# A change to a kernel

A Trainium2 kernel in Tile for eight cores. Each change is traced through the code before it is run; then its result is given, and at the end why.

## The inputs

From the reference program:

~~~python
kernel_name = 'mk_sandwich_d1_jaxref_r8_8caa69'
~~~

The reference program's inputs, by name, type and shape, before any split over the cores:

~~~text
L0_attn_x: bfloat16 [16, 256, 128]
L0_attn_fw_in_w: bfloat16 [512, 128]
L0_attn_fw_conv_w: bfloat16 [256, 1, 4]
L0_attn_fw_conv_b: bfloat16 [256]
L0_attn_fw_xproj_w: bfloat16 [40, 256]
L0_attn_fw_dt_w: bfloat16 [256, 8]
L0_attn_fw_dt_b: bfloat16 [256]
L0_attn_fw_Alog: bfloat16 [256, 16]
L0_attn_fw_Dp: bfloat16 [256]
L0_attn_fw_out_w: bfloat16 [128, 256]
L0_attn_bw_in_w: bfloat16 [512, 128]
L0_attn_bw_conv_w: bfloat16 [256, 1, 4]
L0_attn_bw_conv_b: bfloat16 [256]
L0_attn_bw_xproj_w: bfloat16 [40, 256]
L0_attn_bw_dt_w: bfloat16 [256, 8]
L0_attn_bw_dt_b: bfloat16 [256]
L0_attn_bw_Alog: bfloat16 [256, 16]
L0_attn_bw_Dp: bfloat16 [256]
L0_attn_bw_out_w: bfloat16 [128, 256]
L0_attn_proj_w: bfloat16 [128, 256]
L0_attn_proj_b: bfloat16 [128]
L0_attn_ln_w: bfloat16 [128]
L0_attn_ln_b: bfloat16 [128]
L0_ffn_w1_w: bfloat16 [512, 128]
L0_ffn_w1_s: bfloat16 [512]
L0_ffn_w2_w: bfloat16 [512, 128]
L0_ffn_w2_s: bfloat16 [512]
L0_ffn_h1_w: bfloat16 [512, 512]
L0_ffn_h1_s: bfloat16 [512]
L0_ffn_h2_w: bfloat16 [512, 512]
L0_ffn_h2_s: bfloat16 [512]
L0_ffn_w3_w: bfloat16 [128, 512]
L0_ffn_w3_s: bfloat16 [128]
~~~

## The kernel

This version passes the check below. Lines that stand in the diff are not repeated here, as marked.

~~~python
import numpy as np
import concourse.bass as bass
from concourse import mybir
AF = mybir.ActivationFunctionType
ALU = mybir.AluOpType
BF = mybir.dt.bfloat16
F32 = mybir.dt.float32
EPS = 1e-5
def input_shard_spec():
    return {"L0_attn_x": (("core_a", "core_b", "hbm"), None, None)}
def kernel(tc, ins, outs):
    from contextlib import ExitStack
    with ExitStack() as es:
        es.enter_context(tc.manual_schedule(engines={mybir.EngineType.Activation, mybir.EngineType.DVE, mybir.EngineType.Pool, mybir.EngineType.PE}))
        body(tc, ins, outs, es)
def body(tc, ins, outs, es):
    nc = tc.nc
    out = outs[0]
    V, S, G, T = nc.vector, nc.scalar, nc.gpsimd, nc.tensor
    A = lambda k: ins["L0_attn_" + k]
    W = lambda k: ins["L0_ffn_" + k]
    DIRS = ("fw", "bw")
    cp = es.enter_context(tc.sbuf_pool(name="cst", bufs=1))
    wp = es.enter_context(tc.sbuf_pool(name="wrk", bufs=2))
    pp = es.enter_context(tc.psum_pool(name="ps", bufs=2))
    dp = es.enter_context(tc.tile_pool(name="dr", bufs=1, space=bass.MemoryType.DRAM))
    def ct(shape, dt, name):
        return cp.tile(shape, dt, name=name)
    x = ct([128, 2, 2, 128], BF, "x")
    ident = ct([128, 128], BF, "ident")
    inw, convw, cvec, alog, xpw, dtw, outw = {}, {}, {}, {}, {}, {}, {}
    for d in DIRS:
        inw[d] = ct([128, 4, 128], BF, "inw" + d)
        convw[d] = ct([128, 2, 4], BF, "convw" + d)
        cvec[d] = ct([128, 3, 2], BF, "cvec" + d)
        xpw[d] = ct([40, 256], BF, "xpw" + d)
        dtw[d] = ct([128, 2, 8], BF, "dtw" + d)
        alog[d] = ct([128, 2, 16], BF, "alog" + d)
        outw[d] = ct([128, 256], BF, "outw" + d)
    def ld(eng, dst, src):
        eng.dma_start(out=dst, in_=src)
    def load(d, what, eng=None):
        eng = eng or nc.sync
        if what == "convw":
            ld(eng, convw[d][:], A(d + "_conv_w")[:, :, :].rearrange("(h p) o k -> p h (o k)", p=128))
        elif what == "inw":
            ld(eng, inw[d][:], A(d + "_in_w")[:, :].rearrange("(b p) i -> p b i", p=128))
        elif what == "alog":
            ld(eng, alog[d][:], A(d + "_Alog")[:, :].rearrange("(h p) n -> p h n", p=128))
        elif what == "xpw":
            ld(eng, xpw[d][:], A(d + "_xproj_w")[:, :])
        elif what == "dtw":
            ld(eng, dtw[d][:], A(d + "_dt_w")[:, :].rearrange("(h p) r -> p h r", p=128))
        else:
            for j, nm in enumerate(("_conv_b", "_dt_b", "_Dp")):
                ld(eng, cvec[d][:, j, :], A(d + nm)[:].rearrange("(h p) -> p h", p=128))
    spm = tc.manual_schedule(engines={mybir.EngineType.SP})
    spm.__enter__()
    load("fw", "convw", nc.scalar)
    load("fw", "inw", nc.scalar)
    ld(nc.sync, x[:, 0], A("x")[0, :, :].rearrange("(p t) d -> p t d", t=2))
    ld(nc.sync, x[:, 1], A("x")[1, :, :].rearrange("(t p) d -> p t d", t=2))
    load("fw", "alog")
    load("fw", "xpw")
    load("fw", "dtw")
    load("fw", "cvec")
    load("bw", "convw")
    load("bw", "inw")
    load("bw", "xpw")
    load("bw", "dtw")
    load("bw", "cvec")
    load("bw", "alog")
    one = ct([128, 1], F32, "one")
    junk = ct([128, 1], F32, "junk")
    wz = ct([128, 256], F32, "wz")
    mhalf = ct([128, 4], F32, "mhalf")
    ones1 = ct([1, 128], BF, "ones1")
    xT = ct([128, 2, 262], BF, "xT")
    Ebw = ct([128, 4, 128, 16], BF, "Ebw")
# ... lines 80 to 87 stand in the diff
    V.memset(xT[:, :, 0:3], 0.0)
    V.memset(xT[:, :, 259:262], 0.0)
    V.memset(ones1[:], 1.0)
    V.memset(Ebw[:, 0], 0.0)
    wzb = wz[:].bitcast(BF)
    S.activation(junk[:], one[:], AF.Exp)
    G.memset(ident[:], 0.0)
    G.affine_select(out=ident[:], in_=ident[:], compare_op=ALU.not_equal, fill=1.0, base=0,
                    pattern=[[-1, 128]], channel_multiplier=1)
    G.tensor_copy(mask[:], ident[:].unsqueeze(2).broadcast_to([128, 128, 4]))
    for a in dA:
        G.memset(a[:, :, 0:1], 0.0)
    def warm(k, n=512, tag="y"):
        for _ in range(k):
            pj = pp.tile([128, 512], F32, name="pj", tag=tag)
            T.matmul(pj[:, :n], lhsT=wzb[:, :128], rhs=wzb[:, :n], start=True, stop=True)
    def rstd_of(mv, k, nm):
        ve = wp.tile([128, k], F32, name="ve", tag="ve")
        V.tensor_scalar_add(ve[:], mv[:, :, 1], EPS)
        rs = wp.tile([128, k], F32, name="rs", tag="rs" + nm)
        G.tensor_tensor(rs[:], ve[:], mhalf[:, :k], ALU.pow)
        return rs
    def stats(srcs, nm):
        k = len(srcs)
        mv = wp.tile([128, k, 2], F32, name="mv", tag="mv" + nm)
        for i, s_ in enumerate(srcs):
            st = wp.tile([128, 6], F32, name="st", tag="st", bufs=4)
            V.bn_stats(st[:], s_)
            V.bn_aggr(mv[:, i, :], st[:])
        return mv, rstd_of(mv, k, nm)
    def tok(s, t):
        return slice(t, 256, 2) if s == 0 else slice(t * 128, (t + 1) * 128)
    cvf, negA, WK, WZ, xpT, WcT, dks = {}, {}, {}, {}, {}, {}, {}
    def prep_a(d):
        na = ct([128, 2, 16], F32, "na" + d)
        S.activation(na[:], alog[d][:], AF.Exp)
        negA[d] = ct([128, 2, 16], F32, "negA" + d)
        G.tensor_scalar(negA[d][:], na[:], -1.0, 0.0, ALU.mult, ALU.add)
    def prep_c(d):
        cvf[d] = ct([128, 3, 2], F32, "cvf" + d)
        G.tensor_copy(cvf[d][:], cvec[d][:])
    def prep_dk(d, h, eng):
        dk = wp.tile([128, 4, 128], BF, name="dk", tag="dk")
        eng.tensor_tensor(dk[:], ident[:].unsqueeze(1).broadcast_to([128, 4, 128]),
                          convw[d][:, h, :].unsqueeze(2).broadcast_to([128, 4, 128]), ALU.mult)
        dks[d, h] = dk
    def prep_w(d, h, evac, tag):
        if d not in WK:
            WK[d] = ct([128, 2, 4, 128], BF, "WK" + d)
# ... lines 137 to 159 stand in the diff
        evac(WZ[d][:], pz[:])
    u, zs, delta, Cb, duT = {}, {}, {}, {}, {}
    def conv(d, h, tag):
        pu = pp.tile([128, 2, 256], F32, name="pu", tag=tag)
        for k in range(4):
            o = k if d == "fw" else 6 - k
            T.matmul(pu[:], lhsT=WK[d][:, h, k, :], rhs=xT[:, :, o:o + 256], start=(k == 0), stop=(k == 3))
        return pu
    def usilu(d, h, pu):
        u[d, h] = ct([128, 2, 256], BF, f"u{d}{h}")
        S.activation(u[d, h][:], pu[:], AF.Silu, bias=cvf[d][:, 0, h:h + 1])
    def zproj(d, h, tag):
        pz = pp.tile([128, 2, 256], F32, name="pzp", tag=tag)
        T.matmul(pz[:], lhsT=WZ[d][:, h, :], rhs=xT[:, :, 3:259], start=True, stop=True)
        return pz
    def zsilu(d, h, pz):
        zs[d, h] = ct([128, 2, 256], BF, f"zs{d}{h}")
        S.activation(zs[d, h][:], pz[:], AF.Silu)
    def bproj(d, tag):
        pb = pp.tile([128, 4, 16], F32, name="pb", tag=tag)
        for i in range(4):
            s, t = divmod(i, 2)
            for h in range(2):
                T.matmul(pb[:, i, :], lhsT=u[d, h][:, s, t * 128:(t + 1) * 128], rhs=xpT[d][:, h, 8:24], start=(h == 0), stop=(h == 1))
        bt = ct([128, 4, 16], BF, "bt" + d)
        V.tensor_copy(bt[:], pb[:])
        return bt
    def cproj(d, evac):
        pc = pp.tile([128, 512], F32, name="pC", tag="m")
        for h in range(2):
            T.matmul(pc[:16, :], lhsT=xpT[d][:, h, 24:40], rhs=u[d, h][:], start=(h == 0), stop=(h == 1))
        cs = ct([16, 512], BF, "cs" + d)
        evac(cs[:], pc[:16, :])
        cd = dp.tile([16, 512], BF, name="cd" + d)
        nc.sync.dma_start(out=cd[:], in_=cs[:])
        Cb[d] = ct([128, 16, 512], BF, "Cb" + d)
        return cd
    def cload(d, cd, q):
        nc.sync.dma_start(out=Cb[d][:, q * 4:q * 4 + 4, :], in_=cd[q * 4:q * 4 + 4, :].unsqueeze(0).broadcast_to([128, 4, 512]))
    def ediag(bt):
        ed = Ed[:]
        nc.sync.dma_start(out=bass.AP(ed.tensor, ed.offset, [[2064, 128], [128 * 2048, 4], [1, 16]]), in_=bt[:])
    def dproj(d, h, tag):
        pd = pp.tile([128, 512], F32, name="pd", tag=tag)
        for h2 in range(2):
            T.matmul(pd[:], lhsT=WcT[d][:, h2, h * 128:(h + 1) * 128], rhs=u[d, h2][:], start=(h2 == 0), stop=(h2 == 1))
        return pd
# ... lines 207 to 216 stand in the diff
        duT[d, h] = ct([128, 4, 128], BF, f"duT{d}{h}")
        evac(duT[d, h][:], pt[:])
    DpD = {}
    def prep_dp(d):
        DpD[d] = ct([128, 2, 128], BF, "DpD" + d)
        for h in range(2):
            G.tensor_scalar(DpD[d][:, h, :], ident[:], cvf[d][:, 2, h:h + 1], 0.0, ALU.mult, ALU.add)
    def table(f):
        S.activation(junk[:], one[:], f)
    VC, SC = V.tensor_copy, S.copy
    warm(6)
    prep_dk("fw", 0, G)
    prep_dk("fw", 1, V)
    ms = [stats([x[:, s, t, :] for t in range(2)], "l1") for s in range(2)]
    prep_a("fw")
    prep_w("fw", 0, SC, "dbu")
    prep_w("fw", 1, SC, "dbu")
    table(AF.Silu)
    prep_c("fw")
    pus = [pp.tile([128, 2, 256], F32, name="pu", tag="dbu") for h in range(2)]
    def ln1(s):
        mv, rs = ms[s]
        pT = pp.tile([128, 2, 128], BF, name="pT", tag="m")
        for t in range(2):
            xn = wp.tile([128, 128], BF, name="xn", tag="xn", bufs=4)
            V.tensor_scalar(xn[:], x[:, s, t, :], mv[:, t, 0:1], rs[:, t:t + 1], ALU.subtract, ALU.mult)
            T.transpose(pT[:, t, :], xn[:], ident[:])
        for t in range(1 if s == 0 else 0):
            VC(xT[:, s, 3:259].rearrange("i (p t) -> i t p", t=2), pT[:])
        if s == 1:
            VC(xT[:, s, 3:259], pT[:].rearrange("i t p -> i (t p)"))
    def conv_s(d, s):
        for h in range(2):
            for k in range(4):
# ... lines 251 to 264 stand in the diff
    prep_dk("bw", 1, G)
    prep_c("bw")
# ... lines 267 to 277 stand in the diff
    for i in range(4):
        nc.sync.dma_start(out=Ed2[i], in_=Ebw[:, 0, :64, :].rearrange("p l n -> p (l n)"))
    cdf = cproj("fw", VC)
    cload("fw", cdf, 0)
# ... lines 282 to 297 stand in the diff
    projw = ct([128, 256], BF, "projw")
    ld(nc.sync, projw[:], A("proj_w")[:, :])
    projb = ct([1, 128], BF, "projb")
    ld(nc.sync, projb[:], A("proj_b")[:].unsqueeze(0))
    lnwb = ct([128, 2, 128], BF, "lnwb")
    ld(nc.sync, lnwb[:, 0, :], A("ln_w")[:].unsqueeze(0).broadcast_to([128, 128]))
    ld(nc.sync, lnwb[:, 1, :], A("ln_b")[:].unsqueeze(0).broadcast_to([128, 128]))
    w12 = ct([128, 2, 4, 128], BF, "w12")
    h12 = wp.tile([128, 2, 4, 512], BF, name="h12", tag="big", bufs=1)
    w3 = ct([128, 512], BF, "w3")
    sv = ct([128, 4, 4], BF, "sv")
    s3 = ct([128, 1], BF, "s3")
    for j, nm in enumerate(("w1", "w2")):
        ld(nc.sync, w12[:, j], W(nm + "_w")[:, :].rearrange("(b p) i -> p b i", p=128))
    for j, nm in enumerate(("h1", "h2")):
        ld(nc.sync, h12[:, j], W(nm + "_w")[:, :].rearrange("(b p) i -> p b i", p=128))
    ld(nc.sync, w3[:], W("w3_w")[:, :])
    for j, nm in enumerate(("w1", "w2", "h1", "h2")):
        ld(nc.sync, sv[:, j, :], W(nm + "_s")[:].rearrange("(b p) -> p b", p=128))
    ld(nc.sync, s3[:], W("w3_s")[:].unsqueeze(1))
    spm.__exit__(None, None, None)
    prT = ct([128, 2, 128], BF, "prT")
    prS = ct([128, 128], BF, "prS")
    Wo = {}
    svf = ct([128, 4, 4], F32, "svf")
    w12T = ct([128, 2, 4, 128], BF, "w12T")
    h12T = ct([128, 2, 4, 512], BF, "h12T")
    w3T = ct([128, 4, 128], BF, "w3T")
    def wt(p4, dst, nm):
        p = pp.tile([128, 4, 128], BF, name="p" + nm, tag="m")
        for b, src in enumerate(p4):
            T.transpose(p[:, b, :], src, ident[:])
        S.copy(dst, p[:, :len(p4), :])
    def prep_pr():
        wt([projw[:, i * 128:(i + 1) * 128] for i in range(2)], prT[:], "pr")
        G.tensor_add(prS[:], prT[:, 0, :], prT[:, 1, :])
    def prep_o(i):
        d = DIRS[i]
        pw = pp.tile([128, 2, 128], F32, name="pwo", tag="m")
        for h in range(2):
            T.matmul(pw[:, h, :], lhsT=outw[d][:, h * 128:(h + 1) * 128], rhs=prT[:, i, :], start=True, stop=True)
        Wo[d] = ct([128, 2, 128], BF, "Wo" + d)
        S.copy(Wo[d][:], pw[:])
    def prep_s():
        G.tensor_copy(svf[:], sv[:])
        G.tensor_scalar(svf[:, 0, :], svf[:, 0, :], 0.5, 0.0, ALU.mult, ALU.add)
        G.tensor_tensor(svf[:, 1, :], svf[:, 1, :], svf[:, 0, :], ALU.mult)
        s3f = ct([128, 1], F32, "s3f")
        G.tensor_copy(s3f[:], s3[:])
        G.tensor_scalar(w3[:], w3[:], s3f[:], 0.0, ALU.mult, ALU.add)
        for b in range(4):
            G.tensor_scalar(w12[:, 1, b, :], w12[:, 1, b, :], svf[:, 1, b:b + 1], 0.0, ALU.mult, ALU.add)
    def ffn_w(i):
        if i < 2:
            wt([w12[:, i, b, :] for b in range(4)], w12T[:, i], "w12")
        elif i < 10:
            j, kb = divmod(i - 2, 4)
            wt([h12[:, j, b, kb * 128:(kb + 1) * 128] for b in range(4)], h12T[:, j, kb, :].rearrange("p (b o) -> p b o", b=4), "h12")
        else:
# ... lines 357 to 369 stand in the diff
            if chunks[i - NB][0] == "fw":
# ... lines 371 to 376 stand in the diff
            pb = pp.tile([128, 2, 2, 256], F32, name="pbu", tag="dbu")
            n0 = c * 2
            for s in range(2):
                for t in range(2):
                    e = Efw[:, n0 // 4, s * 2 + t, :, n0 % 4:n0 % 4 + 2] if n0 < 8 else Efw2[:, s * 2 + t, :, n0 - 8:n0 - 6]
# ... lines 382 to 387 stand in the diff
                n = c * 4 + n2 * 2
                for t in range(2):
                    T.matmul(pb[:, n2 * 2:n2 * 2 + 2, t * 128:(t + 1) * 128], lhsT=duT[d, h][:, s * 2 + t, :],
# ... lines 391 to 619 stand in the diff
    dbu(0)
# ... lines 621 to 657 stand in the diff
~~~

## The check

Each version is built for the chip and then run in the instruction-level simulator with its race detector on. The run must end, and the outputs must be finite and agree with the reference within bounds. A version can fail by a data race, a semaphore race, a deadlock, NaN or inf, wrong values, a read of memory that it has not written, or a refusal by the build. The simulator fills memory that was never written with NaN and refuses most reads of bytes that still belong to an earlier tile. Tile gives a tile its slot at its first write; tiles of one tag take their slots in the order in which the code first writes them, while other ready work may be reordered; a deadlock over slots is found when the kernel is built.

## Change 1, to the kernel above

~~~diff
--- before.py
+++ after.py
@@ -80,8 +80,9 @@
     Ed = dp.tile([4, 128, 2048], BF, name="Ed")
     Ed2 = dp.tile([4, 128, 1024], BF, name="Ed2")
     mask = ct([128, 128, 4], BF, "mask")
-    NB = 7
-    dA = [ct([128, 4, 256], F32, f"dA{i}") for i in range(NB)]
+    NB = 8
+    dAt = [ct([128, 2, 4, 256], F32, f"dA{i}") for i in range(4)]
+    dA = [dAt[i // 2][:, i % 2] for i in range(NB)]
     V.memset(one[:], 1.0)
     V.memset(wz[:], 0.0)
     V.memset(mhalf[:], -0.5)
@@ -137,23 +138,23 @@
         pw = pp.tile([128, 4, 128], F32, name="pw", tag=tag)
         T.matmul(pw[:], lhsT=inw[d][:, h, :], rhs=dks[d, h][:], start=True, stop=True)
         evac(WK[d][:, h], pw[:])
-    def prep_x(d):
-        pz = pp.tile([128, 128 + 512], BF, name="pz", tag="m")
+    def prep_x(d, e1, e2, tag="m"):
+        pz = pp.tile([128, 128 + 512], BF, name="pz", tag=tag)
         for h in range(2):
             T.transpose(pz[:8, 128 + h * 128:256 + h * 128], dtw[d][:, h, :], ident[:])
         for h in range(2):
             T.transpose(pz[:, h * 40:h * 40 + 40], xpw[d][:, h * 128:(h + 1) * 128], ident[:40, :40])
         dtT = ct([8, 256], BF, "dtT" + d)
-        V.tensor_copy(dtT[:], pz[:8, 128:384])
+        e1(dtT[:], pz[:8, 128:384])
         xpT[d] = ct([128, 2, 40], BF, "xpT" + d)
-        V.tensor_copy(xpT[d][:], pz[:, 0:80].rearrange("p (h c) -> p h c", h=2))
-        pc = pp.tile([128, 2, 256], F32, name="pc", tag="m")
+        e2(xpT[d][:], pz[:, 0:80].rearrange("p (h c) -> p h c", h=2))
+        pc = pp.tile([128, 2, 256], F32, name="pc", tag=tag)
         for h in range(2):
             T.matmul(pc[:, h, :], lhsT=xpw[d][0:8, h * 128:(h + 1) * 128], rhs=dtT[:], start=True, stop=True)
         WcT[d] = ct([128, 2, 256], BF, "WcT" + d)
         return pc
-    def prep_z(d, evac):
-        pz = pp.tile([128, 2, 128], BF, name="pzz", tag="m")
+    def prep_z(d, evac, tag="m"):
+        pz = pp.tile([128, 2, 128], BF, name="pzz", tag=tag)
         for h in range(2):
             T.transpose(pz[:, h, :], inw[d][:, 2 + h, :], ident[:])
         WZ[d] = ct([128, 2, 128], BF, "WZ" + d)
@@ -207,10 +208,12 @@
     def dsoft(d, h, pd):
         delta[d, h] = ct([128, 2, 256], F32, f"delta{d}{h}")
         S.activation(delta[d, h][:].rearrange("p s l -> p (s l)"), pd[:], AF.Softplus, bias=cvf[d][:, 1, h:h + 1])
-    def dus(d, h, evac):
+    def du_mul(d, h):
         du = wp.tile([128, 2, 256], BF, name="du", tag="du", bufs=2)
         V.tensor_mul(du[:], delta[d, h][:], u[d, h][:])
-        pt = pp.tile([128, 4, 128], BF, name="pt", tag="m")
+        return du
+    def du_tr(d, h, du, evac, tag):
+        pt = pp.tile([128, 4, 128], BF, name="pt", tag=tag)
         for i in range(4):
             s, t = divmod(i, 2)
             T.transpose(pt[:, i, :], du[:, s, t * 128:(t + 1) * 128], ident[:])
@@ -251,14 +254,17 @@
                 o = k if d == "fw" else 6 - k
                 T.matmul(pus[h][:, s, :], lhsT=WK[d][:, h, k, :], rhs=xT[:, s, o:o + 256], start=(k == 0), stop=(k == 3),
                          skip_group_check=True)
-    pcw = prep_x("fw")
+    pcw = prep_x("fw", VC, VC)
     warm(2)
     ln1(0)
     SC(WcT["fw"][:], pcw[:])
     warm(1, 256)
     conv_s("fw", 0)
     ln1(1)
+    prep_z("fw", SC, "m")
+    pcw = prep_x("bw", SC, SC, "y")
     conv_s("fw", 1)
+    prep_z("bw", SC, "m")
     for h in range(2):
         usilu("fw", h, pus[h])
     prep_dk("bw", 0, G)
@@ -267,11 +273,14 @@
     prep_dp("fw")
     prep_w("bw", 0, VC, "y")
     table(AF.Softplus)
-    pd = dproj("fw", 0, "m")
-    dsoft("fw", 0, pd)
+    pd = [dproj("fw", 0, "m")]
     bt = bproj("fw", "y")
-    Efw = ct([128, 2, 4, 128, 4], BF, "Efw")
-    Efw2 = ct([128, 4, 128, 8], BF, "Efw2")
+    pd.append(dproj("fw", 1, "dbu"))
+    prep_w("bw", 1, VC, "y")
+    for h in range(2):
+        dsoft("fw", h, pd[h])
+    Efw = wp.tile([128, 4096], BF, name="Efw", tag="ea", bufs=1)[:].rearrange("p (q i l n) -> p q i l n", q=2, i=4, n=4)
+    Efw2 = wp.tile([128, 4096], BF, name="Efw2", tag="eb", bufs=1)[:].rearrange("p (i l n) -> p i l n", i=4, n=8)
     def efw(eng, q, a=0, b=4):
         eng.tensor_tensor(Efw[:, q, :, :, a:b], mask[:, :, a:b].unsqueeze(1).broadcast_to([128, 4, 128, b - a]),
                           bt[:, :, q * 4 + a:q * 4 + b].unsqueeze(2).broadcast_to([128, 4, 128, b - a]), ALU.mult)
@@ -282,16 +291,17 @@
     ed2 = Ed2[:]
     nc.sync.dma_start(out=bass.AP(ed2.tensor, ed2.offset, [[1032, 128], [128 * 1024, 4], [1, 8]]), in_=bt[:, :, 8:16])
     cload("fw", cdf, 1)
-    nc.sync.dma_start(out=Efw2[:].rearrange("p i l n -> p i (l n)"), in_=Ed2[:].rearrange("i p c -> p i c"))
+    nc.sync.dma_start(out=Efw2.rearrange("p i l n -> p i (l n)"), in_=Ed2[:].rearrange("i p c -> p i c"))
     cload("fw", cdf, 2)
     cload("fw", cdf, 3)
     for i in range(4):
         nc.sync.dma_start(out=Ed[i], in_=Ebw[:, 0].rearrange("p l n -> p (l n)"))
     table(AF.Exp)
+    efw(G, 1)
+    warm(4, tag="m")
+    du0 = du_mul("fw", 0)
     efw(V, 0)
-    efw(G, 1)
-    warm(4)
-    dus("fw", 0, VC)
+    du_tr("fw", 0, du0, VC, "m")
     prep_dp("bw")
     for d in DIRS:
         ld(nc.sync, outw[d][:], A(d + "_out_w")[:, :])
@@ -357,13 +367,14 @@
             wt([w3[:, b * 128:(b + 1) * 128] for b in range(4)], w3T[:], "w3")
     yps, yg, pbs, hhs, gs = {}, {}, {}, {}, {}
     chunks = [("fw", 0, h, c) for h in range(2) for c in range(8)] + \
-             [("bw", s, h, c) for s in range(2) for h in range(2) for c in range(4)]
+             [("bw", 0, h, c) for h in range(2) for c in range(4)] + \
+             [("hf", t, h, c) for t in (1, 0) for h in range(2) for c in range(2)]
     LAST = len(chunks) - 1
     def exps(i):
         d, s, h, c = chunks[i]
         a = dA[i % NB]
         if d == "fw":
-            av = a[:].rearrange("p (s n) l -> p s n l", s=2)
+            av = a.rearrange("p (s n) l -> p s n l", s=2)
             for n in range(2):
                 S.activation(av[:, :, n, 1:256], delta[d, h][:, :, 1:256], AF.Exp, scale=negA[d][:, h, c * 2 + n:c * 2 + n + 1])
         else:
@@ -371,6 +382,26 @@
                 G.memset(a[:, :, 255:256], 0.0)
             for n in range(4):
                 S.activation(a[:, n, 0:255], delta[d, h][:, s, 0:255], AF.Exp, scale=negA[d][:, h, c * 4 + n:c * 4 + n + 1])
+    def pair_view(k):
+        return dAt[k][:].rearrange("p u n l -> p u (n l)").rearrange("p u (n l) -> p u n l", l=128)
+    def exps_pair(k):
+        h, c = divmod(k, 2)
+        av = pair_view(k)
+        for n in range(8):
+            S.activation(av[:, :, n, :], delta["bw", h][:, 1, :].rearrange("p (u l) -> p u l", u=2), AF.Exp,
+                         scale=negA["bw"][:, h, c * 8 + n:c * 8 + n + 1])
+        G.memset(av[:, 1, :, 127:128], 0.0)
+    carry = {}
+    def carry_in(k):
+        av = pair_view(k)
+        cy = wp.tile([128, 8], BF, name="cy", tag="cy", bufs=2)
+        G.tensor_tensor(cy[:], av[:, 0, :, 127], hhs[24 + k][:].rearrange("p (n l) -> p n l", l=128)[:, :, 0], ALU.mult)
+        G.memset(av[:, 0, :, 127:128], 0.0)
+        carry[k] = cy
+    def da_of(i):
+        if i < 24:
+            return dA[i % NB].rearrange("p n l -> p (n l)")
+        return dAt[(i - 24) % 4][:, 1 if i < 28 else 0].rearrange("p n l -> p (n l)")
     def dbu(i, fill=True):
         d, s, h, c = chunks[i]
         if d == "fw":
@@ -382,6 +413,16 @@
                     T.matmul(pb[:, s, :, t * 128:(t + 1) * 128], lhsT=duT[d, h][:, s * 2 + t, :],
                              rhs=e.rearrange("p l n -> p n l"), start=(t == 0), stop=(t == 1), skip_group_check=True)
             pbs[i] = pb[:].rearrange("p s n l -> p (s n l)")
+        elif d == "hf":
+            pb = pp.tile([128, 8, 128], F32, name="pbu", tag="dbu")
+            for n2 in range(2):
+                n = c * 8 + n2 * 4
+                T.matmul(pb[:, n2 * 4:n2 * 4 + 4, :], lhsT=duT["bw", h][:, 2 + s, :],
+                         rhs=Ebw[:, 2 + s, :, n:n + 4].rearrange("p l n -> p n l"), start=True, stop=(s == 1), skip_group_check=True)
+                if s == 0:
+                    T.matmul(pb[:, n2 * 4:n2 * 4 + 4, 127], lhsT=ident[:], rhs=carry[i - 28][:, n2 * 4:n2 * 4 + 4],
+                             start=False, stop=True, skip_group_check=True)
+            pbs[i] = pb[:].rearrange("p n l -> p (n l)")
         else:
             pb = pp.tile([128, 4, 256], F32, name="pbu", tag="dbu")
             for n2 in range(2):
@@ -391,229 +432,246 @@
                              rhs=Ebw[:, s * 2 + t, :, n:n + 2].rearrange("p l n -> p n l"), start=(t == 0), stop=(t == 1),
                              skip_group_check=True)
             pbs[i] = pb[:].rearrange("p n l -> p (n l)")
-    def scan(i):
-        d, s, h, c = chunks[i]
-        hh = wp.tile([128, 1024], BF, name="hh", tag="hh", bufs=4)
-        hhs[i] = hh
-        av = dA[i % NB][:].rearrange("p n l -> p (n l)")
-        bv = pbs[i]
+    def scan(i, a=0, b=1024):
+        d = chunks[i][0]
+        if i not in hhs:
+            hhs[i] = wp.tile([128, 1024], BF, name="hh", tag="hh", bufs=4)
+        hh = hhs[i][:, a:b]
+        av, bv = da_of(i)[:, a:b], pbs[i][:, a:b]
         if d == "fw":
-            V.tensor_tensor_scan(hh[:], av, bv, 0.0, ALU.mult, ALU.add)
+            V.tensor_tensor_scan(hh, av, bv, 0.0, ALU.mult, ALU.add)
         else:
             V.tensor_tensor_scan(hh[:, ::-1], av[:, ::-1], bv[:, ::-1], 0.0, ALU.mult, ALU.add)
-    def cmul(i, eng=None):
+    def cmul(i, eng=None, n0=0, n1=8):
         eng = eng or G
         d, s, h, c = chunks[i]
+        if i not in gs:
+            gs[i] = wp.tile([128, 1024], BF, name="g", tag="g", bufs=4)
+        g = gs[i][:]
         if d == "fw":
-            g = wp.tile([128, 2, 2, 256], BF, name="g", tag="g", bufs=4)
-            eng.tensor_tensor(g[:], hhs[i][:].rearrange("p (s n l) -> p s n l", s=2, n=2),
+            eng.tensor_tensor(g.rearrange("p (s n l) -> p s n l", s=2, n=2), hhs[i][:].rearrange("p (s n l) -> p s n l", s=2, n=2),
                               Cb[d][:, c * 2:c * 2 + 2, :].rearrange("p n (s l) -> p s n l", s=2), ALU.mult)
+        elif d == "bw":
+            eng.tensor_tensor(g.rearrange("p (n l) -> p n l", n=4), hhs[i][:].rearrange("p (n l) -> p n l", n=4),
+                              Cb[d][:, c * 4:c * 4 + 4, 0:256], ALU.mult)
         else:
-            g = wp.tile([128, 4, 256], BF, name="g", tag="g", bufs=4)
-            eng.tensor_tensor(g[:], hhs[i][:].rearrange("p (n l) -> p n l", n=4), Cb[d][:, c * 4:c * 4 + 4, s * 256:(s + 1) * 256], ALU.mult)
-        gs[i] = g
-    def yacc(i):
+            eng.tensor_tensor(g.rearrange("p (n l) -> p n l", n=8)[:, n0:n1, :], hhs[i][:].rearrange("p (n l) -> p n l", n=8)[:, n0:n1, :],
+                              Cb["bw"][:, c * 8 + n0:c * 8 + n1, 256 + s * 128:384 + s * 128], ALU.mult)
+    def yacc(i, n0=0, n1=8):
         d, s, h, c = chunks[i]
         key = (d, s, h)
-        if c == 0:
-            yps[key] = pp.tile([128, 512], F32, name="yp", tag="y")
-            yp = yps[key]
+        if c == 0 and n0 == 0:
+            yp = yps[key] = pp.tile([128, 512], F32, name="yp", tag="y")
             if d == "fw":
                 T.matmul(yp[:], lhsT=DpD[d][:, h, :], rhs=u[d, h][:], start=True, stop=False)
+            elif d == "bw":
+                T.matmul(yp[:, :256], lhsT=DpD[d][:, h, :], rhs=u[d, h][:, s, :], start=True, stop=False)
             else:
-                T.matmul(yp[:, :256], lhsT=DpD[d][:, h, :], rhs=u[d, h][:, s, :], start=True, stop=False)
+                T.matmul(yp[:, :128], lhsT=DpD["bw"][:, h, :], rhs=u["bw", h][:, 1, s * 128:(s + 1) * 128], start=True, stop=False)
         yp = yps[key]
+        g = gs[i][:]
         if d == "fw":
+            gv = g.rearrange("p (s n l) -> p s n l", s=2, n=2)
             for n in range(2):
-                T.matmul(yp[:], lhsT=ident[:], rhs=gs[i][:, :, n, :], start=False, stop=(c == 7 and n == 1))
+                T.matmul(yp[:], lhsT=ident[:], rhs=gv[:, :, n, :], start=False, stop=(c == 7 and n == 1))
+        elif d == "bw":
+            for n in range(4):
+                T.matmul(yp[:, :256], lhsT=ident[:], rhs=g[:, n * 256:(n + 1) * 256], start=False, stop=(c == 3 and n == 3))
         else:
-            for n in range(4):
-                T.matmul(yp[:, :256], lhsT=ident[:], rhs=gs[i][:, n, :], start=False, stop=(c == 3 and n == 3))
+            for n in range(n0, n1):
+                T.matmul(yp[:, :128], lhsT=ident[:], rhs=g[:, n * 128:(n + 1) * 128], start=False, stop=(c == 1 and n == 7))
     def ygate(i):
         d, s, h, c = chunks[i]
-        yp = yps[d, s, h]
         if d == "fw" and c == 7:
             yg[d, h] = ct([128, 2, 256], BF, f"yg{d}{h}")
-            V.tensor_mul(yg[d, h][:], yp[:].rearrange("p (s l) -> p s l", s=2), zs[d, h][:])
+            V.tensor_mul(yg[d, h][:], yps[d, s, h][:].rearrange("p (s l) -> p s l", s=2), zs[d, h][:])
         elif d == "bw" and c == 3:
             yg[d, s, h] = ct([128, 256], BF, f"yg{d}{s}{h}")
-            V.tensor_mul(yg[d, s, h][:], yp[:, :256], zs[d, h][:, s, :])
+            V.tensor_mul(yg[d, s, h][:], yps[d, s, h][:, :256], zs[d, h][:, s, :])
+        elif d == "hf" and c == 1:
+            if s == 1:
+                yg["bw", 1, h] = ct([128, 256], BF, f"ygb1{h}")
+            V.tensor_mul(yg["bw", 1, h][:, s * 128:(s + 1) * 128], yps[d, s, h][:, :128], zs["bw", h][:, 1, s * 128:(s + 1) * 128])
     class Post:
-        def __init__(self, s, tag):
-            self.s, self.tag = s, tag
+        def __init__(self, s, ts, nm, tag):
+            self.s, self.ts, self.nm, self.tag = s, ts, nm, tag
+            self.k = len(ts)
+            self.N = 128 * self.k
         def ps(self, shape, dt, name, tag=None):
             return pp.tile(shape, dt, name=name, tag=tag or self.tag)
-        def po_a(self, tag="m"):
+        def sb(self, shape, dt, name):
+            return wp.tile(shape, dt, name=name, tag=name + self.nm, bufs=1)
+        def stats(self, f, nm):
+            self.mv, self.rs = stats([f(i) for i in range(self.k)], nm + self.nm)
+        def po_a(self, tag=None):
             s = self.s
-            self.po = po = self.ps([128, 2, 128], F32, "po", tag)
-            for t in range(2):
-                T.matmul(po[:, t, :], lhsT=ones1[:], rhs=projb[:], start=(t == 0), stop=False, skip_group_check=True)
-                T.matmul(po[:, t, :], lhsT=xT[:, s, 3:259][:, tok(s, t)], rhs=prS[:], start=False, stop=False, skip_group_check=True)
+            self.po = po = self.ps([128, self.k, 128], F32, "po", tag)
+            for i, t in enumerate(self.ts):
+                T.matmul(po[:, i, :], lhsT=ones1[:], rhs=projb[:], start=(i == 0), stop=False, skip_group_check=True)
+                T.matmul(po[:, i, :], lhsT=xT[:, s, 3:259][:, tok(s, t)], rhs=prS[:], start=False, stop=False, skip_group_check=True)
                 for h in range(2):
-                    T.matmul(po[:, t, :], lhsT=yg["fw", h][:, s, tok(s, t)], rhs=Wo["fw"][:, h, :], start=False, stop=False, skip_group_check=True)
-                T.matmul(po[:, t, :], lhsT=yg["bw", s, 0][:, tok(s, t)], rhs=Wo["bw"][:, 0, :], start=False, stop=False, skip_group_check=True)
+                    T.matmul(po[:, i, :], lhsT=yg["fw", h][:, s, tok(s, t)], rhs=Wo["fw"][:, h, :], start=False, stop=False, skip_group_check=True)
+                T.matmul(po[:, i, :], lhsT=yg["bw", s, 0][:, tok(s, t)], rhs=Wo["bw"][:, 0, :], start=False, stop=False, skip_group_check=True)
         def po_b(self):
             s, po = self.s, self.po
-            for t in range(2):
-                T.matmul(po[:, t, :], lhsT=yg["bw", s, 1][:, tok(s, t)], rhs=Wo["bw"][:, 1, :], start=False, stop=(t == 1), skip_group_check=True)
+            for i, t in enumerate(self.ts):
+                T.matmul(po[:, i, :], lhsT=yg["bw", s, 1][:, tok(s, t)], rhs=Wo["bw"][:, 1, :], start=False, stop=(i == self.k - 1), skip_group_check=True)
         def ln_a(self):
             po = self.po
-            self.mv, self.rs = stats([po[:, t, :] for t in range(2)], "p1")
-            self.t0 = wp.tile([128, 2, 128], F32, name="t0", tag="t0", bufs=1)
-            for t in range(2):
-                V.scalar_tensor_tensor(self.t0[:, t, :], po[:, t, :], self.mv[:, t, 0:1], lnwb[:, 0, :], ALU.subtract, ALU.mult)
+            self.stats(lambda i: po[:, i, :], "p1")
+            self.t0 = self.sb([128, self.k, 128], F32, "t0")
+            for i in range(self.k):
+                V.scalar_tensor_tensor(self.t0[:, i, :], po[:, i, :], self.mv[:, i, 0:1], lnwb[:, 0, :], ALU.subtract, ALU.mult)
         def ln_b(self):
-            t1 = wp.tile([128, 2, 128], F32, name="t1", tag="t1", bufs=1)
-            for t in range(2):
-                V.scalar_tensor_tensor(t1[:, t, :], self.t0[:, t, :], self.rs[:, t:t + 1], lnwb[:, 1, :], ALU.mult, ALU.add)
-            self.mv, self.rs = stats([t1[:, t, :] for t in range(2)], "p2")
-            for t in range(2):
-                V.tensor_scalar(t1[:, t, :], t1[:, t, :], self.mv[:, t, 0:1], 0.0, ALU.subtract, ALU.add)
-            self.t1 = t1
+            t1 = self.t1 = self.sb([128, self.k, 128], F32, "t1")
+            for i in range(self.k):
+                V.scalar_tensor_tensor(t1[:, i, :], self.t0[:, i, :], self.rs[:, i:i + 1], lnwb[:, 1, :], ALU.mult, ALU.add)
+            self.stats(lambda i: t1[:, i, :], "p2")
+            for i in range(self.k):
+                V.tensor_scalar(t1[:, i, :], t1[:, i, :], self.mv[:, i, 0:1], 0.0, ALU.subtract, ALU.add)
         def ln_c(self):
-            x2 = wp.tile([128, 2, 128], F32, name="x2", tag="x2")
-            for t in range(2):
-                V.scalar_tensor_tensor(x2[:, t, :], self.t1[:, t, :], self.rs[:, t:t + 1], x[:, self.s, t, :], ALU.mult, ALU.add)
-            self.x2 = x2
-            self.mv, self.rs = stats([x2[:, t, :] for t in range(2)], "p3")
-        def ln_d(self):
-            pT = self.ps([128, 256], BF, "pT2")
-            for t in range(2):
+            x2 = self.x2 = self.sb([128, self.k, 128], F32, "x2")
+            for i, t in enumerate(self.ts):
+                V.scalar_tensor_tensor(x2[:, i, :], self.t1[:, i, :], self.rs[:, i:i + 1], x[:, self.s, t, :], ALU.mult, ALU.add)
+            self.stats(lambda i: x2[:, i, :], "p3")
+        def ln_d(self, evac):
+            pT = self.ps([128, self.N], BF, "pT2")
+            for i in range(self.k):
                 xn = wp.tile([128, 128], BF, name="xn2", tag="xn", bufs=4)
-                V.tensor_scalar(xn[:], self.x2[:, t, :], self.mv[:, t, 0:1], self.rs[:, t:t + 1], ALU.subtract, ALU.mult)
-                T.transpose(pT[:, t * 128:(t + 1) * 128], xn[:], ident[:])
-            self.xT2 = wp.tile([128, 256], BF, name="xn2T", tag="xn2T")
-            VC(self.xT2[:], pT[:])
-            self.hT = wp.tile([128, 4, 256], BF, name="hT", tag="hT", bufs=1)
+                V.tensor_scalar(xn[:], self.x2[:, i, :], self.mv[:, i, 0:1], self.rs[:, i:i + 1], ALU.subtract, ALU.mult)
+                T.transpose(pT[:, i * 128:(i + 1) * 128], xn[:], ident[:])
+            self.xT2 = self.sb([128, self.N], BF, "xn2T")
+            evac(self.xT2[:], pT[:])
+            if self.s == 0:
+                hb = wp.tile([128, 4096], BF, name="hba", tag="ea", bufs=1)[:, :3072]
+            else:
+                if "hb" not in yg:
+                    yg["hb"] = wp.tile([128, 4096], BF, name="hbb", tag="eb", bufs=1)
+                hb = yg["hb"][:, self.ts[0] * 2048:self.ts[0] * 2048 + 1536]
+            self.hT, self.g0, self.g1 = [hb[:, a * 4 * self.N:(a + 1) * 4 * self.N].rearrange("p (j n) -> p j n", j=4) for a in range(3)]
+            self.gl = {}
         def glu_mm(self, j):
-            pa = self.ps([128, 2, 256], F32, "pa")
+            pa = self.ps([128, 2, self.N], F32, "pa")
             for i in range(2):
                 T.matmul(pa[:, i, :], lhsT=w12T[:, i, j, :], rhs=self.xT2[:], start=True, stop=True)
-            th = wp.tile([128, 256], F32, name="th", tag="th")
+            th = wp.tile([128, self.N], F32, name="th", tag="th" + self.nm, bufs=2)
             S.activation(th[:], pa[:, 0, :], AF.Tanh, scale=svf[:, 0, j:j + 1])
-            return pa, th
-        def glu_v(self, j, pa, th):
-            sa = wp.tile([128, 256], F32, name="sa", tag="sa")
+            self.gl[j] = pa, th
+        def glu_v(self, j):
+            pa, th = self.gl[j]
+            sa = wp.tile([128, self.N], F32, name="sa", tag="sa" + self.nm, bufs=2)
             V.scalar_tensor_tensor(sa[:], th[:], 1.0, pa[:, 0, :], ALU.add, ALU.mult)
             V.tensor_mul(self.hT[:, j, :], pa[:, 1, :], sa[:])
         def hid(self, l, js):
-            cur = self.hT if l == 0 else self.g0
-            if js[0] == 0:
-                nx = wp.tile([128, 4, 256], BF, name="gT", tag=f"gT{l}", bufs=1)
-                if l == 0:
-                    self.g0 = nx
-                else:
-                    self.g1 = nx
-            nx = self.g0 if l == 0 else self.g1
+            cur, nx = (self.hT, self.g0) if l == 0 else (self.g0, self.g1)
             for j in js:
-                pg = self.ps([128, 256], F32, "pg")
+                pg = self.ps([128, self.N], F32, "pg")
                 for k in range(4):
                     T.matmul(pg[:], lhsT=h12T[:, l, k, j * 128:(j + 1) * 128], rhs=cur[:, k, :], start=(k == 0), stop=(k == 3))
                 S.activation(nx[:, j, :], pg[:], AF.Gelu, scale=svf[:, 2 + l, j:j + 1])
         def fin_a(self):
-            self.po = po = self.ps([128, 2, 128], F32, "po3")
-            for t in range(2):
+            self.po = po = self.ps([128, self.k, 128], F32, "po3")
+            for i in range(self.k):
                 for k in range(4):
-                    T.matmul(po[:, t, :], lhsT=self.g1[:, k, t * 128:(t + 1) * 128], rhs=w3T[:, k, :], start=(k == 0), stop=(k == 3))
-            self.mv, self.rs = stats([po[:, t, :] for t in range(2)], "p4")
-            self.y = wp.tile([128, 2, 128], F32, name="y", tag="t0", bufs=1)
-            for t in range(2):
-                V.tensor_scalar(self.y[:, t, :], po[:, t, :], self.mv[:, t, 0:1], 0.0, ALU.subtract, ALU.add)
+                    T.matmul(po[:, i, :], lhsT=self.g1[:, k, i * 128:(i + 1) * 128], rhs=w3T[:, k, :], start=(k == 0), stop=(k == 3))
+            self.stats(lambda i: po[:, i, :], "p4")
+            self.y = self.sb([128, self.k, 128], F32, "t0")
+            for i in range(self.k):
+                V.tensor_scalar(self.y[:, i, :], po[:, i, :], self.mv[:, i, 0:1], 0.0, ALU.subtract, ALU.add)
         def fin_b(self):
-            self.ob = wp.tile([128, 256], BF, name="ob", tag="ob")
-            for t in range(2):
-                V.scalar_tensor_tensor(self.ob[:, t * 128:(t + 1) * 128], self.y[:, t, :], self.rs[:, t:t + 1], self.x2[:, t, :], ALU.mult, ALU.add)
+            self.ob = self.sb([128, self.N], BF, "ob")
+            for i in range(self.k):
+                V.scalar_tensor_tensor(self.ob[:, i * 128:(i + 1) * 128], self.y[:, i, :], self.rs[:, i:i + 1], self.x2[:, i, :], ALU.mult, ALU.add)
         def gather(self):
             s = self.s
             if "ev" not in yg:
-                yg["ev"] = wp.tile([128, 2, 8, 256], BF, name="ev", tag="big", bufs=1)
-            ev = yg["ev"][:, s]
+                yg["ev"] = wp.tile([128, 4 * 8 * 128], BF, name="ev", tag="big", bufs=1)
+            o = 0 if s == 0 else 2048 + self.ts[0] * 1024
+            ev = yg["ev"][:, o:o + 8 * self.N].rearrange("p (r f) -> p r f", r=8)
             with tc.collective(replica_groups=[list(range(8))], shared_outs=[ev], sems=1) as cc:
                 (recv,) = cc.sems
                 inc = cc.remote_dma_broadcast_einops(ev, self.ob[:], remote_sem=recv, repeat="R p f -> S p R f")
                 cc.wait_inc(recv, inc, acquire=[ev])
-            ov = out[:, :, :].rearrange("(r s) (p t) d -> s p r (t d)", s=2, t=2)
             if s == 0:
-                nc.sync.dma_start(out=ov[s], in_=ev)
+                nc.sync.dma_start(out=out[:, :, :].rearrange("(r s) (p t) d -> s p r (t d)", s=2, t=2)[0], in_=ev)
             else:
-                for t in range(2):
-                    ot = out[:, :, :].rearrange("(r s) (t p) d -> s t p r d", s=2, t=2)
-                    nc.sync.dma_start(out=ot[s, t], in_=ev[:, :, t * 128:(t + 1) * 128])
-    P0, P1 = Post(0, "m"), Post(1, "dbu")
+                nc.sync.dma_start(out=out[:, :, :].rearrange("(r s) (t p) d -> s t p r d", s=2, t=2)[1, self.ts[0]], in_=ev)
+    P0, PU, PL = Post(0, (0, 1), "a", "m"), Post(1, (1,), "b", "m"), Post(1, (0,), "c", "dbu")
     ex = {}
-    def slot_pre(i):
+    def slot(i):
         if i == 0:
-            prep_w("bw", 1, VC, "y")
-            prep_z("fw", SC)
-            prep_z("bw", SC)
+            ex["du"] = du_mul("fw", 1)
+            du_tr("fw", 1, ex["du"], SC, "y")
+            SC(WcT["bw"][:], pcw[:])
             prep_a("bw")
         elif i == 1:
-            pcw = prep_x("bw")
-            SC(WcT["bw"][:], pcw[:])
-            ex["z0"] = zproj("fw", 0, "y")
+            ex["u0"] = conv("bw", 0, "m")
         elif i == 2:
-            ex["u0"] = conv("bw", 0, "m")
-        elif i == 3:
             ex["u1"] = conv("bw", 1, "m")
         elif i == 4:
+            ex["z0"] = zproj("fw", 0, "y")
             table(AF.Silu)
             usilu("bw", 0, ex["u0"])
             usilu("bw", 1, ex["u1"])
-            ex["z1"] = zproj("fw", 1, "m")
             zsilu("fw", 0, ex["z0"])
-            zsilu("fw", 1, ex["z1"])
+        elif i == 6:
+            zsilu("fw", 1, zproj("fw", 1, "m"))
+            zsilu("bw", 0, zproj("bw", 0, "m"))
+            zsilu("bw", 1, zproj("bw", 1, "y"))
+            table(AF.Softplus)
+        elif i == 7:
             for h in range(2):
-                zsilu("bw", h, zproj("bw", h, "m"))
-            table(AF.Softplus)
-        elif i == 5:
-            dsoft("fw", 1, dproj("fw", 1, "m"))
-            dsoft("bw", 0, dproj("bw", 0, "m"))
-        elif i == 6:
-            dsoft("bw", 1, dproj("bw", 1, "m"))
+                dsoft("bw", h, dproj("bw", h, "m"))
             table(AF.Exp)
-            dus("fw", 1, VC)
-        elif i == 9:
+        elif i == 8:
             btb = bproj("bw", "m")
             ediag(btb)
             nc.sync.dma_start(out=Ebw[:].rearrange("p i l n -> p i (l n)"), in_=Ed[:].rearrange("i p c -> p i c"))
+        elif i == 9:
             cdb = cproj("bw", SC)
             for q in range(4):
                 cload("bw", cdb, q)
-        elif i == 10:
-            dus("bw", 0, SC)
-        elif i == 11:
-            dus("bw", 1, SC)
-            prep_s()
+        elif i in (10, 11):
+            du_tr("bw", i - 10, du_mul("bw", i - 10), SC, "m")
+            if i == 11:
+                prep_s()
         elif i == 12:
             prep_pr()
         elif i in (13, 14):
             prep_o(i - 13)
-        elif 15 <= i <= 25:
+        elif 15 <= i <= 24:
             ffn_w(i - 15)
-    def slot_post(i):
-        if i == 24:
+        if i == 25:
+            ffn_w(10)
             P0.po_a()
-        elif i == 26:
             P0.po_b()
             P0.ln_a()
+        elif i == 26:
+            P0.ln_b()
         elif i == 27:
-            P0.ln_b()
+            P0.ln_c()
+            table(AF.Gelu)
         elif i == 28:
-            P0.ln_c()
+            P0.ln_d(SC)
+            P0.glu_mm(0)
+            P0.glu_mm(1)
         elif i == 29:
-            P0.ln_d()
-            table(AF.Gelu)
-            ex["g0"] = P0.glu_mm(0)
-            ex["g1"] = P0.glu_mm(1)
+            P0.glu_v(0)
+            P0.glu_v(1)
+            P0.glu_mm(2)
+            P0.glu_mm(3)
         elif i == 30:
-            P0.glu_v(0, *ex["g0"])
-            P0.glu_v(1, *ex["g1"])
-            for j in (2, 3):
-                P0.glu_v(j, *P0.glu_mm(j))
+            P0.glu_v(2)
+            P0.glu_v(3)
+            PU.po_a()
+            PU.po_b()
+            PU.ln_a()
+            P0.hid(0, [0, 1])
         elif i == 31:
-            P0.hid(0, [0, 1, 2, 3])
-    ne = 0
-    upto = {0: 5, 1: 6, 2: 7, 3: 8, 4: 8, 5: 8, 6: 10, 7: 11}
+            PU.ln_b()
+            P0.hid(0, [2, 3])
+    ne = ny = 0
+    upto = {0: 5, 1: 7, 2: 9, 3: 10, 4: 10, 5: 10, 6: 10, 7: 12}
     for _ in range(3):
         exps(ne)
         ne += 1
@@ -621,37 +679,56 @@
     for i in range(LAST + 1):
         if i < LAST:
             dbu(i + 1)
-        slot_pre(i)
-        scan(i)
-        while ne < min(upto.get(i, i + 4), LAST + 1):
+        if i < LAST:
+            scan(i)
+        else:
+            scan(i, 512, 1024)
+            scan(i, 0, 512)
+        while ne < min(upto.get(i, i + 5), 24):
             exps(ne)
             ne += 1
+        if i in (17, 19, 21, 23):
+            exps_pair((i - 17) // 2)
+        if 25 <= i <= 28:
+            carry_in(i - 25)
         if i < LAST:
             cmul(i)
-        if i >= 3:
-            yacc(i - 3)
-            ygate(i - 3)
-        slot_post(i)
-    cmul(LAST, V)
-    P1.po_a("y")
-    yacc(LAST - 2)
+        lag = 3 if i < 23 else 2
+        while ny <= i - lag:
+            yacc(ny)
+            ygate(ny)
+            ny += 1
+        slot(i)
+    cmul(LAST, G, 4, 8)
+    cmul(LAST, V, 0, 4)
+    PL.po_a("y")
     yacc(LAST - 1)
-    yacc(LAST)
+    yacc(LAST, 0, 8)
+    PU.ln_c()
     ygate(LAST)
-    P1.po_b()
-    P1.ln_a()
-    P0.hid(1, [0, 1])
-    P1.ln_b()
-    P0.hid(1, [2, 3])
-    P1.ln_c()
+    PL.po_b()
+    PL.ln_a()
+    PU.ln_d(SC)
+    PL.ln_b()
+    for j in range(4):
+        PU.glu_mm(j)
+        PU.glu_v(j)
+    PL.ln_c()
+    P0.hid(1, [0, 1, 2, 3])
+    PL.ln_d(VC)
+    for j in range(4):
+        PL.glu_mm(j)
+        PL.glu_v(j)
+    PU.hid(0, [0, 1, 2, 3])
     P0.fin_a()
-    P1.ln_d()
+    PL.hid(0, [0, 1, 2, 3])
     P0.fin_b()
-    for j in range(4):
-        P1.glu_v(j, *P1.glu_mm(j))
     P0.gather()
-    P1.hid(0, [0, 1, 2, 3])
-    P1.hid(1, [0, 1, 2, 3])
-    P1.fin_a()
-    P1.fin_b()
-    P1.gather()
+    PU.hid(1, [0, 1, 2, 3])
+    PL.hid(1, [0, 1, 2, 3])
+    PU.fin_a()
+    PU.fin_b()
+    PU.gather()
+    PL.fin_a()
+    PL.fin_b()
+    PL.gather()
~~~

### Trace

**Step 1. The diff, hunk by hunk.**
- `NB = 8`; four `dAt` tiles [128,2,4,256] F32, with `dA` now views of them.
- `prep_x` and `prep_z` take evacuation functions and a PSUM tag.
- `dus` is split into `du_mul` and `du_tr`.
- Setup: bw `prep_x` on tag `y`, earlier `prep_z`, second fw `dproj` on `dbu`, `prep_w("bw", 1)` earlier.
- `Efw`/`Efw2` become `wp` tiles, tags `ea`/`eb`, bufs=1.
- `chunks`: 16 fw, 8 bw (sequence 0), 8 `hf` (128-token halves of sequence 1). `exps_pair`, `carry_in`, `da_of` and an `hf` branch of `dbu` are new.
- `scan`, `cmul`, `yacc`, `ygate` gain ranges and `hf`. `Post` is generalised to three instances. `gather` slices one `ev` tile three ways.
- Slot schedule, exponent schedule and tail are rewritten.

**Step 2. Is the setup order free of slot cycles?** The four compute engines keep code order, so a slot released, in code, before the tile that needs it closes no cycle.
Tag `m`: fw `pz` and `pc`; `pT` of `ln1(0)` follows the two `VC` evacuations; `SC(WcT["fw"][:], pcw[:])` precedes `ln1(1)`.
Tag `y`: bw `pz` is drained by `SC`, but bw `pc` stays live until `SC(WcT["bw"][:], pcw[:])` in `slot(0)`. Meanwhile `y` is used by `prep_w("bw", 0, ...)`, `bproj("fw", "y")`, `prep_w("bw", 1, ...)` and `du_tr("fw", 1, ..., "y")`. Each is drained before the next and needs one slot. Slots come from a free pool, so the second slot serves them all.
`pd[1]` on `dbu` follows the `usilu` reads of `pus` and is drained by `dsoft` before `dbu(0)`.
`pcw` is rebound to the bw tile after the fw copy, so `slot(0)` reads the right one. No cycle.

**Step 3. Loop PSUM slots.** `dbu(i + 1)` comes before `scan(i)`, so two `dbu` tiles are live and `scan(i)` frees one before `dbu(i + 2)`. An `hf` tile [128,8,128] F32 is 4 KiB, like the others: 4 banks for `dbu`, 2 for `m`, 2 for `y`, 8 in all.
Tag `m`: `u0` at slot 1 and `u1` at slot 2 hold both slots until the `usilu` calls in slot 4; slot 3 takes none, and `z0` uses `y`. At slot 28 `pT2` is drained and `pa` 0 and 1 hold both slots; `glu_v(0)`, `glu_v(1)` in slot 29 precede `glu_mm(2)`. Slot 30 frees both before `PU.po_a()`.
Tag `y`: a `yp` holds one slot; slots 4 and 6 borrow the other. In the tail `PL.po` takes one and the last `yp` the other, after `ygate(29)`.

**Step 4. Does `dA` get overwritten too early?** At i, `exps` reaches at most chunk i+4 in the steady part. Its buffer was chunk i-4's, already scanned. Early: i=2 reaches chunk 8, `dA[0]`, after `scan(0)`; i=3 reaches 9, after `scan(1)`. At i=12 chunk 16 is written; `chunks[16 - 8]` is fw, so column 255 is zeroed, and the same holds through 23.
Pairs: k=0 at i=17 overwrites `dA[0]`, `dA[1]`, last used by chunks 16 and 17, both scanned. k=3 at i=23 follows `scan(22)` and `scan(23)`. `exps` stops at 24. `delta["fw", 1]` now comes from setup; bw deltas come in slot 7, before chunk 16 at i=12.

**Step 5. Is the half-scan arithmetic right?** For k, h,c = divmod(k,2); chunks 24+k and 28+k carry the same h,c. `av[:, u, n, l]` is exp at token u*128+l, state c*8+n. Token 255 is zeroed by `av[:, 1, :, 127:128]`. The upper half scans backwards in `[:, 1]`, resetting at each n.
The lower half needs a[127]*h[128]. `carry_in` multiplies `av[:, 0, :, 127]` by `hhs[24 + k]` at l=0, then zeroes that coefficient. The product enters PSUM column 127 through `ident`.
Could that matmul lose its base? Each n2 range is 512 fp32, exactly one bank. The first matmul has `start=True` and covers it; the second has `start=False` and adds, as the Trainium skill's PSUM page says for set bits. The bits belong to that bank alone.

**Step 6. Is `carry` ready, and `cy` free?** `carry_in(0)` at i=25 follows `scan(24)`; `dbu(28)` runs at i=27. `carry_in(2)` at 27 needs slot 0's release: `dbu(28)` is earlier in that same trip. `carry_in(3)` at 28 follows `dbu(29)`, and `dbu(31)` at i=30 reads it. With four `hh` buffers, `hhs[28]` replaces `hhs[24]`, whose last readers ran at i=24 and 25.

**Step 7. Split last chunk.** `scan(31, 512, 1024)` then `(0, 512)` cuts between n=3 and n=4, where the coefficient is zero, so seed 0.0 is right. `cmul` writes n 4..8 on Pool and 0..4 on Vector, disjoint halves, all SBUF operands. `yacc(LAST, 0, 8)` reads both.
With lag 2, i=31 finishes `ny`=29; the tail does 30 and 31.

**Step 8. Post inputs.** `P0.po_b()` at i=25 needs chunk 23: yacc'd at i=25, before `slot(25)`. `PU` at slot 30 needs columns 128..255 of both `yg["bw", 1, h]`: chunk 27 is gated at i=29. `PL.po_a` needs chunk 29's gate, done at i=31, and `po_b` follows `ygate(LAST)`.

**Step 9. Reused SBUF.** P0 uses 3*4*256 = 3072 of `ea`'s 4096; `Efw` was last read for chunk 11, and P0 writes at i=29. PU takes 2048..3583 and PL 0..1535 of `eb`. `Efw2` was last read for chunk 15. `ev`: P0 0..2047, PL 2048..3071, PU 3072..4095; `h12` was last read by `ffn_w(9)` at i=24.
`t0` is reused by `self.y` after `ln_b`. Each region is written before it is read: `glu_v` fills `hT`, `hid` fills `g0` and then `g1`.

**Step 10. Space, in bytes.** Constants: `dAt` 32768, `Cb` 32768, `Ebw` 16384, `delta` 8192, `h12T` 8192, the rest 47328: about 145632. Work pool: `ea`/`eb` 16384, `big` 8192, `hh` 8192, `g` 8192, `th`+`sa` 8192, the rest 15232: about 64384. Sum 210016, against about 212,800. It fits by roughly 2.8 KB, if small tiles pad to 32 bytes and no omitted line allocates more.

**Step 11. Collectives.** Three gathers, in one order on all cores, on disjoint slices with separate `cc.sems`. Shapes: `ob` [128,N], `ev` [128,8,N]; the output slices match at [128,8,N]. The Trainium skill does not say how the collective builder treats slices of one tile, but the earlier version sliced `ev[:, s]` too.

**Step 12. Weighing.** No step found a fault. The tight points are SBUF space and the long-held bw `pcw` on tag `y`. The riskiest new access is the carry matmul into column 127, closed by `start=True, stop=(s == 1)` on the full-bank matmul before it and by `carry_in` two trips ahead. The forecast is a pass.

Verdict before the run: it passes the check (chance of passing: 77 in 100).

### Result

The version passed the check.

## Why change 1 passed

A near version read memory that it had not written, or went out of bounds:

~~~text
concourse.bass_interp.WorkerFailure: Worker process crashed during simulation: 1 (exit code 1), 2 (exit code 1), 3 (exit code 1), 4 (exit code 1), 5 (exit code 1), 6 (exit code 1), 7 (exit code 1), 8 (exit code 1)
Worker 1 raised RuntimeError: Attempt to read data for sbuf tensor hh_1275 (id: 223) accessed memory that's potentially conflicting with
- hh_1147 (line 438, id: 197)
(The other workers' errors are in this exception's `raised`, and on stderr.)
~~~

From that version to this one:

~~~diff
--- before.py
+++ after.py
@@ -435,5 +435,5 @@
     def scan(i, a=0, b=1024):
         d = chunks[i][0]
-        if a == 0 or i not in hhs:
+        if i not in hhs:
             hhs[i] = wp.tile([128, 1024], BF, name="hh", tag="hh", bufs=4)
         hh = hhs[i][:, a:b]
~~~

The easiest place to break was the split last chunk: `scan(i, 512, 1024)`, then `scan(i, 0, 512)`. Both calls must fill one `hh` tile, because `cmul(LAST, G, 4, 8)` reads columns 512 to 1023 and `cmul(LAST, V, 0, 4)` reads 0 to 511 through the same `hhs[i]`. `if i not in hhs:` ensures it: the first call creates the tile, the second finds it.

The near version differs only there: `if a == 0 or i not in hhs:`. With a=0 the second call made a second tile and rebound `hhs[31]`. It wrote only columns 0 to 511; the upper half stayed in the abandoned tile. The message reports a read of `hh_1275` conflicting with `hh_1147`, two tiles of tag `hh` (bufs=4). The read is likely Pool's `cmul` of n 4..8, and `hh_1147` likely the slot's previous owner, chunk 28 if slots rotate; the message names neither instruction nor chunk. For unsplit chunks the first call already has a=0, so both conditions act alike.

The deciding rule, that the simulator refuses most reads of bytes still belonging to an earlier tile, comes from the check and the message. `cmul` keeps its own split in one tile by `if i not in gs:`. Zero coefficients between n=3 and n=4 keep seed 0.0 right.

The trace in hindsight. The forecast was right. Step 7 came nearest: it checked the zero coefficient at the cut, the disjoint `g` halves and that `yacc(LAST, 0, 8)` reads both. It did not ask whether both `scan` calls reach one `hh` tile, which is what `if i not in hhs:` settles and the near version broke. Step 10 recounts exactly: 145632 + 64384 = 210016, leaving about 2,800 bytes; its doubt over padding is settled by the build, and no allocation is omitted, since every line left out of the listing stands in the diff. Step 11 left open how the collective builder treats slices of one tile; this run accepted them. A chip run is not run.

To carry over. When one operation on a tile is split into ranged calls with a lazy allocation, check that the allocation condition depends on the chunk alone, so that whichever range comes first, every later range and reader gets the same tile.
